# A change to a kernel

A Trainium2 kernel in raw Bass. Each change is traced through the code before it is run; then its result is given, and at the end why.

## The inputs

From the reference program:

~~~python
kernel_name = 'mk_adj_preln_d1_adj_r2_1c3452'
~~~

The reference program's inputs, by name, type and shape:

~~~text
x: float32 [2048, 256]
adj: int32 [2048, 2048]
nodemask: int32 [2048]
L0_gnn_h_target: float32 [2048, 256]
L0_gnn_ln1_scale: float32 [256]
L0_gnn_ln1_bias: float32 [256]
L0_gnn_Wq: float32 [256, 256]
L0_gnn_bq: float32 [256]
L0_gnn_Wk: float32 [256, 256]
L0_gnn_bk: float32 [256]
L0_gnn_Wv: float32 [256, 256]
L0_gnn_bv: float32 [256]
L0_gnn_Wo: float32 [256, 256]
L0_gnn_bo: float32 [256]
L0_gnn_ln2_scale: float32 [256]
L0_gnn_ln2_bias: float32 [256]
L0_gnn_W1: float32 [256, 1024]
L0_gnn_W2: float32 [1024, 256]
~~~

## The kernel

This version passes the check below. Parts that the changes do not touch are left out, as marked.

~~~python
from contextlib import ExitStack
import concourse.bass as bass
from concourse import mybir
F32 = mybir.dt.float32
F32R = mybir.dt.float32r
BF16 = mybir.dt.bfloat16
I32 = mybir.dt.int32
ACT = mybir.ActivationFunctionType
ALU = mybir.AluOpType
AX_X = mybir.AxisListType.X
P = 128
HEADS = 8
HD = 32
EPS = 1e-5
SAFE = 60.0
# ... lines 16 to 22 stand in the diff
def graph_attention(nc, x, adj, nodemask, h_target, ln1_scale, ln1_bias, Wq, bq, Wk, bk, Wv, bv, Wo, bo,
                    ln2_scale, ln2_bias, W1, W2, out):
    S, D = x.shape
    FF = W1.shape[1]
    NCH = S // CHUNK
    ST = S // P
    DC = D // P
    FC = FF // P
    GROUPS = D // P
    PER = P // HD
    PAIRS = PER // 2
    UG = ST * PAIRS
    UNITS = GROUPS * UG
    AUX = 3 * HD
    KROWS = AUX + 2
    QSCALE = float(HD) ** -0.5
    STACKS = 16 * 3 * PER
# ... lines 40 to 45 stand in the diff
    def add_index(g, i, pair):
        return g * OPS + max(ADDED.index(i) - 1, 0) * PAIRS + pair
    x_rows = x.rearrange("(n p) d -> p n d", p=P)
    ht_rows = h_target.rearrange("(n p) d -> p n d", p=P)
    out_rows = out.rearrange("(n p) d -> p n d", p=P)
    adj_rows = adj.rearrange("(n p) s -> n p s", p=P)
    ht_saved = nc.dram_tensor("ht_saved", [S, D], F32).ap()
    hts_rows = ht_saved.rearrange("(n p) d -> p n d", p=P)
    ctx_saved = nc.dram_tensor("ctx_saved", [D, S], F32).ap()
    sums_saved = nc.dram_tensor("sums_saved", [HEADS, S], F32).ap()
    inverse_saved = nc.dram_tensor("inverse_saved", [HEADS, S], F32).ap()
    with ExitStack() as ctx:
        def sb(name, shape, dt, scope=ctx):
            return scope.enter_context(nc.sbuf_tensor(name, shape, dt))
        def sem(name):
            return ctx.enter_context(nc.semaphore(name))
        slot = [ctx.enter_context(nc.psum_tensor(f"slot{i}", [P, 2, CHUNK], F32)) for i in range(SLOTS)]
        acc = ctx.enter_context(nc.psum_tensor("acc", [P, 2, CHUNK], F32))
        side = ctx.enter_context(nc.psum_tensor("side", [P, 2, CHUNK], F32))
# ... lines 65 to 73 stand in the diff
        kbias = sb("kbias", [P, GROUPS], F32)
        qbias = sb("qbias", [P, GROUPS], F32)
        vmean = sb("vmean", [P, GROUPS], F32)
# ... lines 77 to 81 left out
        kmax = sb("kmax", [P, GROUPS], F32)
        nmax = sb("nmax", [P, GROUPS], F32)
        bound = sb("bound", [P, 1], F32)
# ... lines 85 to 92 stand in the diff
        early = att.enter_context(ExitStack())
        xs = sb("xs", [P, ST, D], F32, early)
        sb("even_halves", [P, 2, ST, CHUNK], BF16, early)
        w_raw = sb("w_raw", [P, 3, DC, D], F32, early)
        wk_hi = sb("wk_hi", [P, DC, D], F32R, early)
        wk_lo = sb("wk_lo", [P, DC, D], F32R, early)
# ... lines 99 to 104 left out
        qst = sb("qst", [P, 2, HEADS, CHUNK], F32R, att)
        maskT = sb("maskT", [P, 2, ST, CHUNK], BF16, att)
        rows = sb("rows", [P, TILES, D], F32, att)
        with ExitStack() as parts:
            late_hi = sb("late_hi", [P, DC, CHUNK], F32R, parts)
            late_lo = sb("late_lo", [P, DC, CHUNK], F32R, parts)
# ... lines 111 to 117 stand in the diff
            proj_odd = sb("proj_odd", [P, GROUPS, CHUNK], F32, early2)
            proj_hi_odd = sb("proj_hi_odd", [P, GROUPS, CHUNK], F32, early2)
            rT_hi = sb("rT_hi", [P, DC, CHUNK], F32R, early2)
            rT_lo = sb("rT_lo", [P, DC, CHUNK], F32R, early2)
            rows_first = sb("rows_first", [P, TILES, D], F32, early2)
            node_row = sb("node_row", [P, S], BF16, early2)
# ... lines 124 to 126 left out
            shift_s = sb("shift_s", [P, ST, 1], F32, early2)
        probs = sb("probs", [P, RING, 2, CHUNK], F32, att)
        psum2 = sb("added", [P, PAIRS, 2, CHUNK], F32, att)
# ... lines 130 to 141 stand in the diff
        g_lo = sb("g_lo", [P, FC, CHUNK], F32R, ffn)
        dT = sb("dT", [P, DC, CHUNK], F32, ffn)
        cT = sb("cT", [P, DC, CHUNK], F32, ffn)
        cT_hi = sb("cT_hi", [P, DC, CHUNK], F32R, ffn)
        cT_lo = sb("cT_lo", [P, DC, CHUNK], F32R, ffn)
        mean_part = sb("mean_part", [P, DC, CHUNK], F32, ffn)
# ... lines 148 to 166 left out
        w1_lo = sb("w1_lo", [P, DC, FF], F32R, ffn)
        w2_hi = sb("w2_hi", [P, FC, D], F32R, ffn)
        w2_lo = sb("w2_lo", [P, FC, D], F32R, ffn)
        sb("odd_mask", [P, ST, CHUNK], BF16, ffn)
        w1_raw = sb("w1_raw", [P, DC, FF], F32, ffn)
        w2_raw = w1_raw[:].rearrange("p c n -> p (c n)").rearrange("p (f d) -> p f d", f=FC)
# ... lines 173 to 178 stand in the diff
        pool_made = sem("pool_made")
        keys_oned = sem("keys_oned")
# ... lines 181 to 194 left out
        k_projected = sem("k_projected")
# ... lines 196 to 199 left out
        k_stacked = sem("k_stacked")
# ... lines 201 to 203 left out
        k_norm_max = sem("k_norm_max")
# ... lines 205 to 211 left out
        projected = sem("projected")
# ... lines 213 to 216 left out
        stacked = sem("stacked")
        q_zeroed = sem("q_zeroed")
# ... lines 219 to 227 left out
        q_copied = sem("q_copied")
        max_adj_in = sem("max_adj_in")
        max_tested = sem("max_tested")
        max_scored = sem("max_scored")
        max_masked = sem("max_masked")
        max_taken = sem("max_taken")
        max_col = sem("max_col")
        max_turned = sem("max_turned")
        max_split = sem("max_split")
        max_stacked = sem("max_stacked")
        scored = sem("scored")
        masked = sem("masked")
        exped = sem("exped")
        used = sem("used")
        added = sem("added")
        context_done = sem("context_done")
        closed = sem("closed")
        evacuated = sem("evacuated")
        saved = sem("saved")
# ... lines 247 to 275 left out
        gate = {n: sem(f"gate_{n}") for n in ("sp", "pool", "dve", "pe")}
# ... lines 277 to 317 left out
        def cols(c):
            return bass.ds(c * CHUNK, CHUNK)
# ... lines 320 to 330 left out
        KBUF = [(proj, proj_hi), (proj_odd, proj_hi_odd)]
        qst_flat = qst[:].rearrange("p b h t -> p (b h) t")
        mask_flat = maskT[:].rearrange("p b i t -> p (b i) t")
        def qpart(c):
            return (1 - c % 2) * HEADS
        @block.sync
        def _(sp):
            def after(semaphore, value):
                sp.wait_ge(semaphore, value)
                sp.sem_inc(gate["sp"], 1)
            def turn_mask(c, t, par):
                after(adj_in, 16 * (c * TILES + t + 1))
                if isinstance(c, int) and c == 0:
                    dst = mask_flat[:, 0:ST, t * P:(t + 1) * P]
                else:
                    dst = mask_flat[:, bass.ds(par * ST, ST), t * P:(t + 1) * P]
                sp.dma_start_transpose(dst, adj_raw[:]).then_inc(mask_turned, 16)
            def keep_rows(src, c):
                after(norm_t, (c + 1) * LN_STEPS)
                sp.dma_start(hts_rows[:, of_chunk(c), :], src[:]).then_inc(ht_kept, 16)
            def stack_queries(c):
                after(split_lo, c + 1)
                base = HEADS if isinstance(c, int) else sp.snap(qpart(c))
                for j in range(PER):
                    for part in range(3):
# ... lines 356 to 358 left out
                        sp.dma_start(qst_flat[HD * part:HD * part + HD, heads, :].bitcast(F32),
                                     src[HD * j:HD * j + HD, :, :]).then_inc(stacked, 16)
                heads = slice(base, base + HEADS) if isinstance(c, int) else bass.ds(base, HEADS)
                dst = qst_flat[AUX:KROWS, heads, :].bitcast(F32).rearrange("r h t -> r (h t)")
                sp.dma_start(dst.rearrange("r (k z) -> r k z", z=ZROW),
                             zeros[:, None, :].to_broadcast([2, HEADS * CHUNK // ZROW, ZROW])
                             ).then_inc(q_zeroed, 16)
            def load_flag():
                return sp.value_load(flag[0:1, 0:1], min_val=0, max_val=1)
            def find_maximum(c, general):
# ... lines 369 to 380 stand in the diff
                    for t in range(TILES):
                        for part in range(2):
                            sp.dma_start(
                                qst_flat[AUX + part:AUX + part + 1, bass.ds(qpart(c), HEADS),
                                         t * P:(t + 1) * P].bitcast(F32),
                                mrow[t * HEADS:(t + 1) * HEADS, part, :].bitcast(F32)).then_inc(max_stacked, 16)
                with sp.Else():
                    sp.sem_inc(q_copied, 16 * (HEADS // 2))
# ... lines 389 to 397 stand in the diff
                sp.wait_ge(inverted, INV * (part + 1))
                sp.dma_start(packed(inverse_saved, part), sums[:, places(part)]).then_inc(inverses_out, 16)
# ... lines 400 to 412 left out
            for c in range(NCH):
                turn_mask(0, c, 0)
                sp.wait_ge(k_split_lo, c + 1)
                whole, hi = KBUF[c % 2]
                for j in range(PER):
                    for part in range(3):
                        src = whole if part == 1 else hi
                        sp.dma_start(kst[HD * part:HD * part + HD, j::PER, c * CHUNK:(c + 1) * CHUNK].bitcast(F32),
                                     src[HD * j:HD * j + HD, :, :]).then_inc(k_stacked, 16)
            keep_rows(rows_first, 0)
            stack_queries(0)
            sp.sem_inc(saved, 32)
            sp.wait_ge(flag_ready, 2)
            general = load_flag()
            sp.sem_inc(flag_read, 1)
            find_maximum(0, general)
            def front(c):
                after(norms, c)
                after(max_turned, c)
                sp.dma_start(rows[:], ht_rows[:, of_chunk(c), :]).then_inc(rows_in, 16)
# ... lines 433 to 440 stand in the diff
            with sp.Fori(0, NCH - 1) as c:
                front(c + 1)
                save_context(c, 0)
                turn_mask(c + 1, 3, (c + 1) % 2)
# ... lines 445 to 452 stand in the diff
            sp.wait_ge(norms, NCH)
            sp.wait_ge(ht_kept, 16 * NCH)
            sp.wait_ge(mask_turned, 16 * TILES * NCH)
            sp.wait_ge(scored, c * UNITS + 1)
            sp.wait_ge(masked, c * UNITS + SLOTS + 1)
            sp.dma_start(wo_raw[:], Wo.rearrange("(c p) n -> p c n", p=P)).then_inc(w3_in, 16)
            sp.dma_start(w1_raw[:], W1.rearrange("(c p) n -> p c n", p=P)).then_inc(w3_in, 16)
            sp.wait_ge(saved, 32 * (c * GROUPS + 1))
# ... lines 461 to 497 left out
        def _(pool):
            def after(semaphore, value):
                pool.wait_ge(semaphore, value)
                pool.sem_inc(gate["pool"], 1)
            def load_adj(c, t, first=False):
                if not first:
                    after(mask_turned, 16 * (c * TILES + t))
                pool.dma_start(adj_raw[:], adj_rows[bass.ds(c * TILES + t, 1)].rearrange("o p s -> (o p) s")
                               ).then_inc(adj_in, 16)
# ... lines 507 to 523 left out
            for c in range(NCH):
# ... lines 525 to 531 left out
                if c:
                    whole, hi = KBUF[(c - 1) % 2]
# ... lines 534 to 538 left out
            whole, hi = KBUF[(NCH - 1) % 2]
            pool.wait_ge(k_split_hi, NCH)
            nc.gpsimd.tensor_tensor(whole[:].bitcast(F32R), whole[:], hi[:], ALU.subtract).then_inc(k_split_lo, 1)
            def turned_lo(c, hi, lo):
                pool.wait_ge(hi_ready, c + 1)
                nc.gpsimd.tensor_tensor(lo, turned_full, hi.bitcast(F32), ALU.subtract).then_inc(lo_ready, 1)
            def queries_lo(c):
                pool.wait_ge(squared, c + 1)
                pool.wait_ge(split_hi, c + 1)
                nc.gpsimd.tensor_tensor(proj[:].bitcast(F32R), proj[:], proj_hi[:], ALU.subtract
# ... lines 549 to 562 stand in the diff
            pool.wait_ge(flag_ready, 2)
            general = pool.value_load(flag[0:1, 0:1], min_val=0, max_val=1)
            pool.sem_inc(flag_read, 1)
            after(mask_turned, 16 * TILES)
            find_maximum(0, general)
            def add_up(c, g, i, pair):
# ... lines 569 to 571 left out
                pool.wait_ge(exped, c * UNITS + (g * ST + i) * PAIRS + pair + 1)
                if i == ADDED[1]:
                    after(closed, c * GROUPS + g + 1)
                    nc.gpsimd.tensor_tensor(psum2[:, pair], at(ADDED[0]), at(i), ALU.add).then_inc(added, 1)
                else:
                    after(added, k - PAIRS + 1 + 1)
                    nc.gpsimd.tensor_tensor(psum2[:, pair], psum2[:, pair], at(i), ALU.add).then_inc(added, 1)
# ... lines 579 to 586 stand in the diff
                    for i in ADDED[1:]:
                        for pair in range(PAIRS):
                            add_up(c, g, i, pair)
                        if (g, i) in todo:
                            todo[g, i]()
            def weight_lo(k):
                dst, src, hi = ((wo_lo, wo_raw[:], wo_hi), (w1_lo, w1_raw[:], w1_hi), (w2_lo, w2_raw, w2_hi))[k]
                pool.wait_ge(w3_hi, k + 1)
                nc.gpsimd.tensor_tensor(dst[:], src, hi[:].bitcast(F32), ALU.subtract).then_inc(w3_lo, 1)
            pool.sem_inc(added, 1)
            with pool.Fori(0, NCH - 1) as c:
                chunk(c, False)
                after(flag_ready, 2 * (c + 1) + 2)
                general = pool.value_load(flag[0:1, 0:1], min_val=0, max_val=1)
# ... lines 601 to 640 left out
        def _(act):
# ... lines 642 to 654 left out
            def source_out(c):
                whole, hi = KBUF[c % 2]
# ... lines 657 to 667 left out
            for c in range(NCH):
# ... lines 669 to 677 left out
                nc.scalar.copy(rT_hi[:], turned_full).then_inc(k_hi, 1)
            source_out(NCH - 1)
            def queries_affine(c, hi, first=False):
                act.wait_ge(turned, c + 1)
                if first:
                    act.wait_ge(k_lo, NCH)
                    act.wait_ge(v_projected, NCH)
                else:
                    act.wait_ge(ht_kept, 16 * (c + 1))
                    act.wait_ge(stacked, STACKS * c)
                    act.wait_ge(max_stacked, 16 * 2 * TILES * c)
                affine(side, affine_out)
# ... lines 690 to 696 stand in the diff
                    nc.scalar.activation(proj[:, g, :], side[:, g, :], ACT.Identity, bias=qbias[:, g:g + 1],
                                         scale=QSCALE).then_inc(proj_out, 1)
            def queries_split(c):
                act.wait_ge(proj_out, GROUPS * (c + 1))
                act.wait_ge(lo_ready, c + 1)
                nc.scalar.activation(squares_late, proj[:], ACT.Square).then_inc(squared, 1)
                nc.scalar.copy(proj_hi[:].bitcast(F32R), proj[:]).then_inc(split_hi, 1)
            queries_affine(0, rT_hi[:], first=True)
            queries_out(0, first=True)
            queries_split(0)
            act.wait_ge(vmean_done, 1)
            nc.scalar.mul(vmean[:], acc[:, 0, 0:GROUPS], 1.0 / S).then_inc(vmean_ready, 1)
            act.wait_ge(vmean_ready, 1)
            act.sem_inc(evacuated, 2)
# ... lines 711 to 718 stand in the diff
                nc.scalar.copy(dst[:], src).then_inc(w3_hi, 1)
# ... lines 720 to 739 stand in the diff
            def context_hi(c):
                act.wait_ge(divided, 4 * (c + 1))
                nc.scalar.copy(cT_hi[:], cT[:]).then_inc(c_hi, 1)
            def turned_y(c):
                act.wait_ge(y_turned, c + 1)
                nc.scalar.copy(yT_hi[:], side[:]).then_inc(y_hi, 1)
# ... lines 746 to 760 left out
                gelu(c)
                turned_y(c + 1)
# ... lines 763 to 771 stand in the diff
                layer_stats(dve, xs[:, ts], stats_s[:, ts], moments_s[:, 0, ts], rstd_s[:, 0, ts], HALF, norm_a,
                            half * per)
                nc.vector.scalar_tensor_tensor(out=shift_s[:, ts], in0=moments_s[:, 0, ts, 0:1], scalar=-1.0,
                                               in1=rstd_s[:, 0, ts], op0=ALU.mult, op1=ALU.mult).then_inc(norm_a, 1)
            def second_norm(half):
                ts = slice(half * HALF, (half + 1) * HALF)
                per = stat_steps(HALF) + HALF
                dve.wait_ge(rectified, HALF * (half + 1))
# ... lines 780 to 803 left out
            def test_mask(c, t):
                dve.wait_ge(mask_turned, 16 * (c * TILES + t + 1))
                if isinstance(c, int) and c == 0:
                    m = mask_flat[:, 0:ST, t * P:(t + 1) * P]
                else:
                    m = mask_flat[:, bass.ds((c % 2) * ST, ST), t * P:(t + 1) * P]
                nc.vector.tensor_scalar(m, m, 0.0, None, ALU.is_equal).then_inc(mask_tested, 1)
# ... lines 811 to 821 left out
            def target_bound(c):
                dve.wait_ge(norms, c + 1)
                nc.vector.tensor_reduce(nmax[:], side[:], AX_X, ALU.max).then_inc(norm_max, 1)
                dve.wait_ge(norm_max, 2 * c + 1)
                nc.vector.tensor_tensor(nmax[:], nmax[:], kmax[:], ALU.mult).then_inc(norm_max, 1)
                dve.wait_ge(norm_max, 2 * c + 2)
                nc.vector.tensor_reduce(bound[:], nmax[:], AX_X, ALU.max).then_inc(bound_col, 1)
            def decide(c, first=False):
                dve.wait_ge(bound_row, c + 1)
                nc.vector.tensor_reduce(bound1[:], side[0:1, 0, 0:P], AX_X, ALU.max).then_inc(flag_ready, 1)
                dve.wait_ge(flag_ready, 2 * c + 1)
                if not first:
                    dve.wait_ge(flag_read, 4 * c)
                nc.vector.tensor_scalar(flag[:], bound1[:], SAFE * SAFE, None, ALU.is_gt).then_inc(flag_ready, 1)
            def load_flag(c):
                dve.wait_ge(flag_ready, 2 * c + 2)
                dve.sem_inc(gate["dve"], 1)
                general = dve.value_load(flag[0:1, 0:1], min_val=0, max_val=1)
                dve.sem_inc(flag_read, 1)
                return general
# ... lines 842 to 872 stand in the diff
                    dve.wait_ge(max_col, 2 * c + 2)
                    nc.vector.tensor_copy(mrow[:, 0, :], mneg).then_inc(max_split, 1)
                    dve.wait_ge(max_split, 2 * c + 1)
# ... lines 876 to 882 stand in the diff
                    dve.sem_inc(max_split, 2)
            target_bound(0)
            decide(0, first=True)
            dve.sem_inc(masked, SLOTS)
            general = load_flag(0)
            find_maximum(0, general)
            def invert(part):
# ... lines 890 to 892 left out
                nc.vector.tensor_scalar(no_edge[:, at], sums[:, at], 0.0, None, ALU.is_equal).then_inc(inverted, 1)
                dve.wait_ge(inverted, base + 1)
                nc.vector.tensor_tensor(sums[:, at], sums[:, at], no_edge[:, at], ALU.add).then_inc(inverted, 1)
                dve.wait_ge(inverted, base + 2)
                nc.vector.reciprocal(sums[:, at], sums[:, at]).then_inc(inverted, 1)
                dve.wait_ge(inverted, base + 3)
                nc.vector.scalar_tensor_tensor(out=sums[:, at], in0=no_edge[:, at], scalar=1.0, in1=sums[:, at],
                                               op0=ALU.is_lt, op1=ALU.mult).then_inc(inverted, 1)
            def ring_free(c, u):
                if u >= RING:
                    return c * UNITS + u - RING + 1
                before = u + (UNITS - 1 - u) // RING * RING
                return c * UNITS + before + 1 - UNITS
            def chunk(c, last):
                n = c + 1
                flagged = []
# ... lines 909 to 916 stand in the diff
                        todo[u]()
                    i = u % UG // PAIRS
                    if u == 0:
                        dve.wait_ge(mask_tested, TILES * (c + 1))
                    dve.wait_ge(scored, c * UNITS + u + 1)
                    dve.wait_ge(used, ring_free(c, u) + RING)
                    k = [add_index(g, j, pr) + 1 for g in range(GROUPS) for j in ADDED for pr in range(PAIRS)
                         if (g * ST + j) * PAIRS + pr <= u - RING]
                    dve.wait_ge(added, c * ADDS + (k[-1] if k else 0) + 1)
# ... lines 926 to 987 left out
        def _(pe):
            def turn(dst, src, t0, signal):
                for t in range(TILES):
# ... lines 991 to 998 stand in the diff
                                   hi[:, d, :], lo[:, d, :], d == 0, d == DC - 1)
                mm.then_inc(signal, 1)
            def take_norms(squares, signal):
                for g in range(GROUPS):
                    mm = pe.matmul(side[:, g, :], headsum[:], squares[:, g, :], start=True, stop=True)
                mm.then_inc(signal, 1)
            def turn_source(c):
                half = c * TILES // HALF
                pe.wait_ge(norm_b, half * (stat_steps(HALF) + HALF) + stat_steps(HALF)
# ... lines 1008 to 1011 left out
            pe.wait_ge(pool_made, 4 + PER)
            turn_source(0)
            pe.wait_ge(w_lo_ready, 3)
            for c in range(NCH):
                if c + 1 < NCH:
                    turn_source(c + 1)
# ... lines 1018 to 1024 stand in the diff
                    for d in range(DC):
                        ts = slice(t * P, (t + 1) * P)
                        mm = three(pe.matmul, acc4[:, t, :], rT_hi[:, d, ts], rT_lo[:, d, ts],
                                   wv_hi[:, d, :], wv_lo[:, d, :], d == 0, d == DC - 1)
# ... lines 1029 to 1051 stand in the diff
                for i in range(ST):
                    mm = pe.matmul(acc[:, 0, g:g + 1], V[:, i, g * P:(g + 1) * P], ones[:, 0:1],
                                   start=(i == 0), stop=(i == ST - 1))
            mm.then_inc(vmean_done, 1)
            bound_to_row(0)
            pe.sem_inc(used, RING)
            pe.sem_inc(closed, 1)
            def load_flag(c):
                pe.wait_ge(flag_ready, 2 * c + 2)
                pe.sem_inc(gate["pe"], 1)
                general = pe.value_load(flag[0:1, 0:1], min_val=0, max_val=1)
                pe.sem_inc(flag_read, 1)
# ... lines 1064 to 1083 stand in the diff
                    pe.sem_inc(max_scored, TILES * HEADS * 2)
                    pe.sem_inc(max_turned, 1)
            general = load_flag(0)
            find_maximum(0, general)
            def scores(c, u):
                g, i, pair = u // UG, u % UG // PAIRS, u % PAIRS
                pe.wait_ge(masked, c * UNITS + u + 1)
                for k in range(2):
                    h = g * PER + 2 * pair + k
                    mm = pe.matmul(slot[u % SLOTS][:, k, :], kst[0:KROWS, h, i * P:(i + 1) * P],
                                   qst_flat[0:KROWS, bass.ds(qpart(c) + h, 1), :].rearrange("p o t -> p (o t)"),
                                   start=True, stop=True)
                mm.then_inc(scored, 1)
            def context(c, g, i):
# ... lines 1098 to 1101 left out
                for j in range(PER):
                    h = g * PER + j
                    mm = pe.matmul(acc[HD * j:HD * j + HD, 0, :], V[:, i, h * HD:(h + 1) * HD],
# ... lines 1105 to 1109 left out
            def add_sums(c, g, i):
                u = (g * ST + i) * PAIRS
                first = i == TAKEN[0]
                if first:
                    pe.wait_ge(evacuated, 2 * (c * GROUPS + g) + 2)
                for j in range(PER):
                    mm = pe.matmul(acc[HD * j:HD * j + HD, 1, :], ones[:], probs[:, (u + j // 2) % RING, j % 2, :],
                                   start=first, stop=False)
                mm.then_inc(used, PAIRS)
            def close(c, g):
                pe.wait_ge(added, c * ADDS + (g + 1) * OPS + 1)
                for j in range(PER):
# ... lines 1122 to 1156 stand in the diff
                pe.wait_ge(c_lo, c + 1)
                for t in range(TILES):
                    ts = slice(t * P, (t + 1) * P)
                    for d in range(DC):
                        mm = three(pe.matmul, side4[:, t, :], cT_hi[:, d, ts], cT_lo[:, d, ts],
                                   wo_hi[:, d, :], wo_lo[:, d, :], d == 0, d == DC - 1)
                mm.then_inc(attended, 1)
# ... lines 1164 to 1166 left out
            def widen(c, first=False):
                pe.wait_ge(y_lo, c + 1)
                for f in range(FC):
# ... lines 1170 to 1172 left out
                    for d in range(DC):
                        mm = three(pe.matmul, slot[f % 2][:, f // 2 % 2, :], w1_hi[:, d, fs], w1_lo[:, d, fs],
                                   yT_hi[:, d, :], yT_lo[:, d, :], d == 0, d == DC - 1)
                    mm.then_inc(ff1, 1)
            def narrow(c, first=False):
# ... lines 1178 to 1180 left out
                for t in range(TILES):
                    ts = slice(t * P, (t + 1) * P)
                    for f in range(FC):
                        mm = three(pe.matmul, acc4[:, t, :], g_hi[:, f, ts], g_lo[:, f, ts],
# ... lines 1185 to 1218 left out
~~~

## The check

Each version is built for the chip and then run in the instruction-level simulator with its race detector on. The run must end, and the outputs must be finite and agree with the reference within bounds. A version can fail by a data race, a semaphore race, a deadlock, NaN or inf, wrong values, a read of memory that it has not written, or a refusal by the build. The simulator fills memory that was never written with NaN and refuses most reads of bytes that still belong to an earlier tile.

## Change 1, to the kernel above

~~~diff
--- before.py
+++ after.py
@@ -16,7 +16,7 @@
 MASKED = -(2.0 ** 100)
 CHUNK = 512
 TILES = CHUNK // P
-RING = 7
+RING = 8
 SLOTS = 2
 RSQRT_GUESS = 0x5F3759DF
 NEWTON = 3
@@ -40,6 +40,7 @@
     HALF = ST // 2
     ZROW = 64
     ADDED = [0, 1, 3, 6, 8, 11, 13]
+    AHEAD = SLOTS + 2
     TAKEN = [i for i in range(ST) if i not in ADDED]
     OPS = (len(ADDED) - 1) * PAIRS
     ADDS = GROUPS * OPS
@@ -65,9 +66,9 @@
         side4 = side[:].rearrange("p a (b c) -> p (a b) c", c=D)
         acc4 = acc[:].rearrange("p a (b c) -> p (a b) c", c=D)
         ident = sb("ident", [P, P], F32)
+        zeros = ident[0:2, P - ZROW:P]
         ones = sb("ones", [P, HD], F32)
         headsum = sb("headsum", [P, P], BF16)
-        zeros = sb("zeros", [2, ZROW], F32)
         gamma1 = sb("gamma1", [P, DC], F32)
         beta1 = sb("beta1", [P, DC], F32)
         nodes = sb("nodes", [P, ST], F32)
@@ -85,8 +86,7 @@
         bound1 = sb("bound1", [1, 1], F32)
         flag = sb("flag", [1, 1], I32)
         mcol = sb("mcol", [P, TILES * HEADS], F32)
-        sums = sb("sums", [P, HEADS * S // P], F32)
-        no_edge = sb("no_edge", [P, HEADS * S // P], F32)
+        mpart = sb("mpart", [P, TILES * HEADS, 2], F32)
         att = ctx.enter_context(ExitStack())
         kst = sb("kst", [P, HEADS, S], F32R, att)
         V = sb("V", [P, ST, D], F32, att)
@@ -111,7 +111,7 @@
         proj = sb("proj", [P, GROUPS, CHUNK], F32, att)
         proj_hi = sb("proj_hi", [P, GROUPS, CHUNK], F32, att)
         adj_raw = sb("adj_raw", [P, S], BF16, att)
-        evac = sb("evac", [P, 2, CHUNK], F32, att)
+        evac = sb("evac", [P, CHUNK], F32, att)
         wq_hi = sb("wq_hi", [P, DC, D], F32R, att)
         wq_lo = sb("wq_lo", [P, DC, D], F32R, att)
         with ExitStack() as early2:
@@ -130,12 +130,10 @@
         turned_full = rows[:].rearrange("p t d -> p (t d)").rearrange("p (d t) -> p d t", d=DC)
         squares_late = turned_full.bitcast(BF16).rearrange("p d t -> p (d t)")[:, 0:GROUPS * CHUNK].rearrange(
             "p (g t) -> p g t", g=GROUPS)
-        squares_early = evac[:].bitcast(BF16).rearrange("p d t -> p (d t)")[:, 0:GROUPS * CHUNK].rearrange(
-            "p (g t) -> p g t", g=GROUPS)
+        squares_early = evac[:].bitcast(BF16).rearrange("p (g t) -> p g t", g=GROUPS)
         mneg = proj[0:TILES * HEADS, 0, 0:P]
         mrow = proj[0:TILES * HEADS, 1, 0:2 * P].bitcast(F32R).rearrange("p (a t) -> p a t", a=2)
-        mpart = evac[:, 0, 0:2 * TILES * HEADS].rearrange("p (a b) -> p a b", b=2)
-        qcopy = [probs[:, k] for k in range(HEADS // 2)]
+        qcopy = [turned_full, proj_hi[:]]
         att.close()
         ffn = ctx.enter_context(ExitStack())
         g_hi = sb("g_hi", [P, FC, CHUNK], F32R, ffn)
@@ -173,6 +171,8 @@
         wo_raw = sb("wo_raw", [P, DC, D], F32, ffn)
         wo_hi = sb("wo_hi", [P, DC, D], F32R, ffn)
         wo_lo = sb("wo_lo", [P, DC, D], F32R, ffn)
+        sums = sb("sums", [P, HEADS * S // P], F32, ffn)
+        no_edge = sb("no_edge", [P, HEADS * S // P], F32, ffn)
         params_in = sem("params_in")
         nodes_in = sem("nodes_in")
         consts = sem("consts")
@@ -369,12 +369,11 @@
                 with sp.If(general):
                     after(stacked, STACKS * (c + 1))
                     after(norms, c + 1)
-                    after(used, c * UNITS + RING)
-                    after(added, c * ADDS + 1)
-                    if isinstance(c, int):
-                        sp.wait_ge(k_stacked, STACKS * NCH)
                     for k in range(HEADS // 2):
-                        sp.dma_start(qcopy[k][0:AUX], qst_flat[0:AUX, bass.ds(qpart(c) + 2 * k, 2), :].bitcast(F32)
+                        if k > 1:
+                            after(max_masked, (c * HEADS // 2 + k - 1) * TILES * PAIRS * 2)
+                        sp.dma_start(qcopy[k % 2][0:AUX],
+                                     qst_flat[0:AUX, bass.ds(qpart(c) + 2 * k, 2), :].bitcast(F32)
                                      ).then_inc(q_copied, 16)
                     after(max_split, 2 * c + 2)
                     after(q_zeroed, 16 * (c + 1))
@@ -389,9 +388,10 @@
                     sp.sem_inc(max_stacked, 16 * 2 * TILES)
             def save_context(c, g):
                 G = c * GROUPS + g
+                after(evacuated, 2 * (G + 1) + 1)
+                sp.dma_start(ctx_saved[g * P:(g + 1) * P, cols(c)], evac[:]).then_inc(saved, 16)
                 after(evacuated, 2 * (G + 1) + 2)
-                sp.dma_start(ctx_saved[g * P:(g + 1) * P, cols(c)], evac[:, 0, :]).then_inc(saved, 16)
-                sp.dma_start(sums_saved[g * PER:(g + 1) * PER, cols(c)], evac[0:P:HD, 1, :]).then_inc(saved, 16)
+                sp.dma_start(sums_saved[g * PER:(g + 1) * PER, cols(c)], evac[0:P:HD, :]).then_inc(saved, 16)
             def load_sums(part):
                 sp.dma_start(sums[:, places(part)], packed(sums_saved, part)).then_inc(sums_in, 16)
             def store_inverses(part):
@@ -433,8 +433,8 @@
                 after(mask_tested, 4 * c)
                 after(masked, (c - 1) * UNITS + SLOTS + 1)
                 turn_mask(c, 0, c % 2)
+                keep_rows(rows, c)
                 turn_mask(c, 1, c % 2)
-                keep_rows(rows, c)
                 turn_mask(c, 2, c % 2)
                 after(scored, (c - 1) * UNITS + 1)
                 stack_queries(c)
@@ -445,8 +445,8 @@
                 after(flag_ready, 2 * (c + 1) + 2)
                 general = load_flag()
                 sp.sem_inc(flag_read, 1)
+                find_maximum(c + 1, general)
                 save_context(c, 1)
-                find_maximum(c + 1, general)
             c = NCH - 1
             sp.wait_ge(stacked, STACKS * NCH)
             sp.wait_ge(max_stacked, 16 * 2 * TILES * NCH)
@@ -549,14 +549,15 @@
                                         ).then_inc(split_lo, 1)
             def find_maximum(c, general):
                 with pool.If(general):
-                    for t in range(TILES):
-                        if t:
-                            after(max_taken, (c * TILES + t) * 2 * HEADS)
-                        pool.dma_start(adj_raw[:], adj_rows[bass.ds(c * TILES + t, 1)].rearrange(
-                            "o p s -> (o p) s")).then_inc(max_adj_in, 16)
-                    after(max_taken, (c + 1) * TILES * 2 * HEADS)
+                    for k in range(HEADS // 2):
+                        for t in range(TILES):
+                            if k or t:
+                                after(max_masked, ((c * HEADS // 2 + k) * TILES + t) * 2 * 2)
+                            pool.dma_start(adj_raw[:], adj_rows[bass.ds(c * TILES + t, 1)].rearrange(
+                                "o p s -> (o p) s")).then_inc(max_adj_in, 16)
+                    after(max_masked, (c + 1) * TILES * 2 * HEADS)
                 with pool.Else():
-                    pool.sem_inc(max_adj_in, 16 * TILES)
+                    pool.sem_inc(max_adj_in, 16 * TILES * HEADS // 2)
             pool.wait_ge(v_projected, NCH)
             turned_lo(0, rT_hi[:], rT_lo[:])
             queries_lo(0)
@@ -579,8 +580,8 @@
             def chunk(c, last):
                 todo = {
                     (0, 1): lambda: load_adj(c + 1, 0), (0, 6): lambda: load_adj(c + 1, 1),
-                    (0, 11): lambda: load_adj(c + 1, 2), (0, 13): lambda: turned_lo(c + 1, late_hi[:], late_lo[:]),
-                    (1, 6): lambda: queries_lo(c + 1), (1, 8): lambda: load_adj(c + 1, 3)}
+                    (0, 8): lambda: turned_lo(c + 1, late_hi[:], late_lo[:]), (0, 11): lambda: load_adj(c + 1, 2),
+                    (0, 13): lambda: queries_lo(c + 1), (1, 3): lambda: load_adj(c + 1, 3)}
                 if last:
                     todo = {(0, 6): lambda: weight_lo(0), (0, 11): lambda: weight_lo(1), (1, 11): lambda: weight_lo(2)}
                 for g in range(GROUPS):
@@ -690,7 +691,7 @@
                 act.wait_ge(affine_out, DC * (c + 1))
                 nc.scalar.copy(hi, turned_full).then_inc(hi_ready, 1)
             def queries_out(c, first=False):
-                act.wait_ge(projected, c + 1)
+                act.wait_ge(projected, GROUPS * (c + 1))
                 if first:
                     act.wait_ge(k_stacked, STACKS * NCH)
                 for g in range(GROUPS):
@@ -711,8 +712,12 @@
             def evacuate(c, g, b):
                 G = c * GROUPS + g
                 act.wait_ge(closed if b else context_done, G + 2 if b else G + 1)
-                act.wait_ge(saved, 32 * G + 32)
-                nc.scalar.copy(evac[:, b, :], acc[:, b, :]).then_inc(evacuated, 1)
+                act.wait_ge(saved, 16 * (2 * G + b) + 32)
+                nc.scalar.copy(evac[:], acc[:, b, :]).then_inc(evacuated, 1)
+            def exponentials(c, u):
+                act.wait_ge(masked, c * UNITS + u + 1 + SLOTS)
+                r = probs[:, u % RING]
+                nc.scalar.activation(r, r, ACT.Exp).then_inc(exped, 1)
             def weight_hi(k):
                 dst, src = ((wo_hi, wo_raw[:]), (w1_hi, w1_raw[:]), (w2_hi, w2_raw))[k]
                 act.wait_ge(w3_in, 32 if k < 2 else 48)
@@ -720,20 +725,22 @@
             def chunk(c, last):
                 n = c + 1
                 todo = {
-                    24: lambda: queries_affine(n, late_hi[:]), 36: lambda: queries_out(n), 38: lambda: queries_split(n)}
+                    15: lambda: queries_affine(n, late_hi[:]), 27: lambda: queries_out(n), 29: lambda: queries_split(n)}
                 if last:
                     todo = {10: lambda: weight_hi(0), 16: lambda: weight_hi(1), 50: lambda: weight_hi(2)}
-                for g in range(GROUPS - 1):
-                    todo[(g + 1) * UG + 2] = lambda: evacuate(c, g, 0)
-                    todo[(g + 1) * UG + 5] = lambda: evacuate(c, g, 1)
-                for u in range(UNITS):
+                for g in range(GROUPS):
+                    todo[(g + 1) * UG + 2] = lambda g=g: evacuate(c, g, 0)
+                    todo[(g + 1) * UG + 4] = lambda g=g: evacuate(c, g, 1)
+                for u in range(AHEAD, UNITS + AHEAD):
                     if u in todo:
                         todo[u]()
-                    act.wait_ge(masked, c * UNITS + u + 1 + SLOTS)
-                    r = probs[:, u % RING]
-                    nc.scalar.activation(r, r, ACT.Exp).then_inc(exped, 1)
-                evacuate(c, GROUPS - 1, 0)
+                    if u < UNITS:
+                        exponentials(c, u)
+                    elif not last:
+                        exponentials(n, u - UNITS)
                 evacuate(c, GROUPS - 1, 1)
+            for u in range(AHEAD):
+                exponentials(0, u)
             with act.Fori(0, NCH - 1) as c:
                 chunk(c, False)
             chunk(NCH - 1, True)
@@ -763,9 +770,8 @@
             gelu(NCH - 1)
         @block.vector
         def _(dve):
-            nc.vector.memset(zeros[:], 0.0).then_inc(k_norm_max, 1)
             nc.vector.memset(kmax[:], 0.0).then_inc(k_norm_max, 1)
-            MADE = 2
+            MADE = 1
             def first_norm(half):
                 ts = slice(half * HALF, (half + 1) * HALF)
                 per = stat_steps(HALF) + 1
@@ -842,31 +848,31 @@
             def find_maximum(c, general):
                 with dve.If(general):
                     dve.wait_ge(stacked, STACKS * (c + 1))
-                    dve.wait_ge(saved, 32 * (c * GROUPS + 1))
-                    k = 0
-                    for t in range(TILES):
-                        dve.wait_ge(max_adj_in, 16 * (c * TILES + t + 1))
-                        nc.vector.tensor_scalar(adj_raw[:], adj_raw[:], 0.0, None, ALU.is_equal
-                                                ).then_inc(max_tested, 1)
-                        dve.wait_ge(max_tested, c * TILES + t + 1)
-                        for h in range(HEADS):
-                            for half in range(2):
-                                step = c * TILES * HEADS * 2 + k
-                                dve.wait_ge(max_scored, step + 1)
-                                if k:
-                                    dve.wait_ge(max_taken, step)
-                                nc.vector.scalar_tensor_tensor(
-                                    out=proj[:].rearrange("p a t -> p (a t)"),
-                                    in0=adj_raw[:, half * 2 * CHUNK:(half + 1) * 2 * CHUNK], scalar=MASKED,
-                                    in1=side[:].rearrange("p a t -> p (a t)"), op0=ALU.mult,
-                                    op1=ALU.add).then_inc(max_masked, 1)
-                                dve.wait_ge(max_masked, step + 1)
-                                nc.vector.tensor_reduce(mpart[:, t * HEADS + h, half:half + 1],
-                                                        proj[:].rearrange("p a t -> p (a t)"), AX_X, ALU.max
-                                                        ).then_inc(max_taken, 1)
-                                k += 1
+                    n = 0
+                    for k in range(HEADS // 2):
+                        for t in range(TILES):
+                            dve.wait_ge(max_adj_in, 16 * ((c * HEADS // 2 + k) * TILES + t + 1))
+                            nc.vector.tensor_scalar(adj_raw[:], adj_raw[:], 0.0, None, ALU.is_equal
+                                                    ).then_inc(max_tested, 1)
+                            dve.wait_ge(max_tested, (c * HEADS // 2 + k) * TILES + t + 1)
+                            for h in (2 * k, 2 * k + 1):
+                                for half in range(2):
+                                    step = c * TILES * HEADS * 2 + n
+                                    dve.wait_ge(max_scored, step + 1)
+                                    if n:
+                                        dve.wait_ge(max_taken, step)
+                                    nc.vector.scalar_tensor_tensor(
+                                        out=proj[:].rearrange("p a t -> p (a t)"),
+                                        in0=adj_raw[:, half * 2 * CHUNK:(half + 1) * 2 * CHUNK], scalar=MASKED,
+                                        in1=side[:].rearrange("p a t -> p (a t)"), op0=ALU.mult,
+                                        op1=ALU.add).then_inc(max_masked, 1)
+                                    dve.wait_ge(max_masked, step + 1)
+                                    nc.vector.tensor_reduce(mpart[:, t * HEADS + h, half:half + 1],
+                                                            proj[:].rearrange("p a t -> p (a t)"), AX_X, ALU.max
+                                                            ).then_inc(max_taken, 1)
+                                    n += 1
                     dve.wait_ge(max_taken, (c + 1) * TILES * HEADS * 2)
-                    nc.vector.tensor_reduce(mcol[:], mpart, AX_X, ALU.max).then_inc(max_col, 1)
+                    nc.vector.tensor_reduce(mcol[:], mpart[:], AX_X, ALU.max).then_inc(max_col, 1)
                     dve.wait_ge(max_turned, c + 1)
                     nc.vector.tensor_scalar(mneg, side[0:TILES * HEADS, 0, 0:P], -1.0, None, ALU.mult
                                             ).then_inc(max_col, 1)
@@ -876,7 +882,7 @@
                     nc.vector.tensor_tensor(mrow[:, 1, :], mneg, mrow[:, 0, :].bitcast(F32), ALU.subtract
                                             ).then_inc(max_split, 1)
                 with dve.Else():
-                    dve.sem_inc(max_tested, TILES)
+                    dve.sem_inc(max_tested, TILES * HEADS // 2)
                     dve.sem_inc(max_masked, TILES * HEADS * 2)
                     dve.sem_inc(max_taken, TILES * HEADS * 2)
                     dve.sem_inc(max_col, 2)
@@ -909,8 +915,8 @@
                 todo = {20: lambda: invert(0)} if last else {
                     6: lambda: target_norm(rows, n),
                     8: lambda: layer_apply(rows, moments, rstd, TILES, norm_t),
-                    14: lambda: test_mask(n, 0), 28: lambda: test_mask(n, 1), 41: lambda: target_bound(n),
-                    44: lambda: test_mask(n, 2), 46: lambda: decide(n), 56: lambda: test_mask(n, 3),
+                    16: lambda: test_mask(n, 0), 24: lambda: test_mask(n, 1), 36: lambda: target_bound(n),
+                    40: lambda: test_mask(n, 2), 42: lambda: decide(n), 54: lambda: test_mask(n, 3),
                     60: lambda: flagged.append(load_flag(n))}
                 for u in range(UNITS):
                     if u in todo:
@@ -991,8 +997,8 @@
                     for d in range(DC):
                         mm = pe.transpose(dst[:, d, t * P:(t + 1) * P], src[:, t0 + t, d * P:(d + 1) * P], ident[:])
                 mm.then_inc(signal, 1)
-            def project(dst, w_hi, w_lo, hi, lo, signal):
-                for g in range(GROUPS):
+            def project(dst, w_hi, w_lo, hi, lo, signal, groups):
+                for g in groups:
                     for d in range(DC):
                         out_cols = slice(g * P, (g + 1) * P)
                         mm = three(pe.matmul, dst[:, g, :], w_hi[:, d, out_cols], w_lo[:, d, out_cols],
@@ -1018,7 +1024,7 @@
                 pe.wait_ge(k_lo, c + 1)
                 if c:
                     pe.wait_ge(k_out, GROUPS * c)
-                project(slot[1], wk_hi, wk_lo, rT_hi, rT_lo, k_projected)
+                project(slot[1], wk_hi, wk_lo, rT_hi, rT_lo, k_projected, range(GROUPS))
                 if c:
                     pe.wait_ge(v_ready, c)
                 for t in range(TILES):
@@ -1029,23 +1035,24 @@
                 mm.then_inc(v_projected, 1)
                 pe.wait_ge(k_squared, c + 1)
                 if c:
-                    pe.wait_ge(k_norm_max, 4 + 2 * c - 1)
+                    pe.wait_ge(k_norm_max, 3 + 2 * c - 1)
                 take_norms(squares_early, k_norms)
             def turn_target(c, src):
                 pe.wait_ge(norm_t, (c + 1) * LN_STEPS)
                 turn(side, src, 0, turned)
-            def project_target(c, hi, lo):
+            def project_target(c, hi, lo, g):
                 pe.wait_ge(lo_ready, c + 1)
-                project(side, wq_hi, wq_lo, hi, lo, projected)
+                project(side, wq_hi, wq_lo, hi, lo, projected, [g])
             def target_norms(c):
                 pe.wait_ge(squared, c + 1)
                 take_norms(squares_late, norms)
             def bound_to_row(c):
                 pe.wait_ge(bound_col, c + 1)
                 pe.transpose(side[0:1, 0, 0:P], bound[:], ident[:]).then_inc(bound_row, 1)
-            pe.wait_ge(k_norm_max, 4 + 2 * NCH - 1)
+            pe.wait_ge(k_norm_max, 3 + 2 * NCH - 1)
             turn_target(0, rows_first)
-            project_target(0, rT_hi, rT_lo)
+            for g in range(GROUPS):
+                project_target(0, rT_hi, rT_lo, g)
             target_norms(0)
             pe.wait_ge(v_ready, NCH)
             for g in range(GROUPS):
@@ -1064,20 +1071,21 @@
                 return general
             def find_maximum(c, general):
                 with pe.If(general):
-                    pe.wait_ge(q_copied, 16 * (HEADS // 2) * (c + 1))
-                    k = 0
-                    for t in range(TILES):
-                        for h in range(HEADS):
-                            for half in range(2):
-                                step = c * TILES * HEADS * 2 + k
-                                if k:
-                                    pe.wait_ge(max_masked, step)
-                                for b in range(2):
-                                    s0 = (2 * half + b) * CHUNK
-                                    mm = pe.matmul(side[:, b, :], qcopy[h // 2][0:AUX, h % 2, t * P:(t + 1) * P],
-                                                   kst[0:AUX, h, s0:s0 + CHUNK].bitcast(F32), start=True, stop=True)
-                                mm.then_inc(max_scored, 1)
-                                k += 1
+                    n = 0
+                    for k in range(HEADS // 2):
+                        pe.wait_ge(q_copied, 16 * (HEADS // 2 * c + k + 1))
+                        for t in range(TILES):
+                            for h in range(2):
+                                for half in range(2):
+                                    if n:
+                                        pe.wait_ge(max_masked, c * TILES * HEADS * 2 + n)
+                                    for b in range(2):
+                                        s0 = (2 * half + b) * CHUNK
+                                        mm = pe.matmul(side[:, b, :], qcopy[k % 2][0:AUX, h, t * P:(t + 1) * P],
+                                                       kst[0:AUX, 2 * k + h, s0:s0 + CHUNK].bitcast(F32),
+                                                       start=True, stop=True)
+                                    mm.then_inc(max_scored, 1)
+                                    n += 1
                     pe.wait_ge(max_col, 2 * c + 1)
                     pe.transpose(side[0:TILES * HEADS, 0, 0:P], mcol[:], ident[:]).then_inc(max_turned, 1)
                 with pe.Else():
@@ -1122,35 +1130,39 @@
                     mm = pe.matmul(acc[HD * j:HD * j + HD, 1, :], ones[:], psum2[:, j // 2, j % 2, :],
                                    start=False, stop=True)
                 mm.then_inc(closed, 1)
+            def queries_ready(c):
+                pe.wait_ge(stacked, STACKS * (c + 1))
+                pe.wait_ge(q_zeroed, 16 * (c + 1))
+                pe.wait_ge(max_stacked, 16 * 2 * TILES * (c + 1))
             def chunk(c, last):
                 n = c + 1
                 todo = {} if last else {
-                    20: lambda: turn_target(n, rows), 30: lambda: project_target(n, late_hi, late_lo),
-                    40: lambda: target_norms(n), 44: lambda: bound_to_row(n)}
-                pe.wait_ge(stacked, STACKS * (c + 1))
-                pe.wait_ge(q_zeroed, 16 * (c + 1))
-                pe.wait_ge(max_stacked, 16 * 2 * TILES * (c + 1))
-                for u in range(-SLOTS, UNITS + 2):
+                    12: lambda: turn_target(n, rows), 22: lambda: project_target(n, late_hi, late_lo, 0),
+                    24: lambda: project_target(n, late_hi, late_lo, 1), 34: lambda: target_norms(n),
+                    38: lambda: bound_to_row(n), 60: lambda: find_maximum(n, load_flag(n)),
+                    61: lambda: queries_ready(n)}
+                for u in range(UNITS):
                     if u in todo:
                         todo[u]()
-                    if u + SLOTS < UNITS:
-                        scores(c, u + SLOTS)
-                    k = u // PAIRS - 1
-                    if k < 0:
-                        continue
+                    if u + AHEAD < UNITS:
+                        scores(c, u + AHEAD)
+                    elif not last:
+                        scores(n, u + AHEAD - UNITS)
+                    k = u // PAIRS
                     if u % PAIRS == 0:
                         context(c, k // ST, k % ST)
                     elif k % ST not in ADDED:
                         add_sums(c, k // ST, k % ST)
-                    if u > UG and u % UG == 2:
-                        close(c, u // UG - 1)
+                    if u == UG:
+                        close(c, 0)
                 close(c, GROUPS - 1)
             pe.wait_ge(keys_oned, 1)
             pe.wait_ge(k_stacked, STACKS * NCH)
+            queries_ready(0)
+            for u in range(AHEAD):
+                scores(0, u)
             with pe.Fori(0, NCH - 1) as c:
                 chunk(c, False)
-                general = load_flag(c + 1)
-                find_maximum(c + 1, general)
             chunk(NCH - 1, True)
             pe.wait_ge(w3_lo, 3)
             def attend(c):
~~~

### Trace

1. The hunks, in order.
 - RING goes 7→8, so `probs` goes 28→32 KiB per partition. AHEAD = 4 is new.
 - `zeros` becomes rows 0–1, columns 64–127 of `ident`. `mpart` gets its own tensor. `sums` and `no_edge` move into the `ffn` scope. `evac` halves to one [P, 512] buffer.
 - `qcopy` shrinks from four `probs` slots to `[turned_full, proj_hi[:]]`.
 - `find_maximum` on all engines is reordered into head pairs k, touching q_copied, max_adj_in, max_tested, max_masked and max_scored.
 - `save_context` uses `evac` twice, with one wait on evacuated per half. `keep_rows` moves forward, and `find_maximum` goes before `save_context(c, 1)`.
 - The pool, ACT and DVE todo positions move. `projected` counts per group. ACT and PE run AHEAD units early and cross the chunk edge. The k_norm_max constants drop by one.
 - PE gets `queries_ready`, and its flag load and `find_maximum` move into todo 60.

2. Sizes: CHUNK 512, TILES 4, PAIRS 2, HEADS 8. `half * 2 * CHUNK` with two halves gives S = 2048, so ST 16 and NCH 4. The unpacking of two 512-wide groups into `side` gives GROUPS 2. UG = 32, UNITS = 64, OPS = 12.

3. Is `zeros` really zero? Rows 0 and 1 of an identity have their ones in columns 0 and 1, so columns 64–127 hold zeros. `ident` exists before PE's first transpose (`pe.wait_ge(pool_made, 4 + PER)`), and `stack_queries` waits on split_lo, which descends from it. The removed memset was one k_norm_max increment, and MADE, `3 + 2 * c - 1` and `3 + 2 * NCH - 1` each fall by one. This closes.

4. Ring of 8. For u < 8, `before = u + 56`, the previous chunk's last user of that slot. For u ≥ 8 the value is c*64+u-7. Both name the slot's previous occupant. DVE unit 40 needs add (1,1), which needs `closed` for group 0. PE closes at u = 32, having issued scores only through 36, so no cycle appears.

5. `evac` single buffer. With G = 0, half 0 waits saved ≥ 32 and half 1 waits saved ≥ 48, so the first store has landed before the overwrite. Each store waits its own evacuated count (3, then 4). Can ACT at 36 hang? SP reaches `save_context(c, 0)` after `stack_queries(c + 1)`, which needs pool (0,13) and ACT 29, both earlier. ACT's 66 comes inside the loop to 67, and half 1 follows the loop. This closes.

6. Query preparation for n = c + 1.
 - DVE applies the layer at 8, PE turns at 12, ACT does affine at 15, and pool makes lo after add i = 8 (exped 17).
 - PE projects at 22 and 24, and ACT reads out at 27 after projected ≥ 2(n+1).
 - ACT splits at 29, PE takes norms at 34, DVE bounds at 36, PE transposes at 38, and DVE decides at 42.
 - Each producer precedes its consumer even with PE four scores ahead. `late_hi` leaves scope before `proj` is allocated and may share its bytes; waiting for both groups before writing `proj` covers that too.

7. `qcopy` reuse. For k = 2, SP waits max_masked ≥ (4c + 1)*16, which means all 16 steps of k = 0 are finished. The rows buffer is free after norms, and `front` later waits max_turned. The overwrites close.

8. The q_copied count: can a wait be met by the wrong DMA? SP issues k = 0 and k = 1 with nothing between them, each adding 16. PE now waits `16 * (HEADS // 2 * c + k + 1)`, so 16 for c = 0, k = 0. The Trainium skill's DMA page warns that two DMAs in flight on one semaphore can fill such a count before the first has landed. The old code waited for all 64. This is a semaphore fault, but only under `If(general)`. Whether the drawn inputs set the flag is not shown.

9. PE across the chunk edge. The loop is
 `if u in todo: todo[u]()`, then `if u + AHEAD < UNITS: scores(c, u + AHEAD)`, `elif not last: scores(n, u + AHEAD - UNITS)`.
 - At u = 0 it scores unit 4. At u = 32 it scores 36. At u = 59 it scores 63.
 - At u = 60, 64 < 64 is false, so it issues `scores(n, 0)`.
 - At u = 61, 62 and 63 it issues scores(n, 1), (n, 2) and (n, 3).
 Todo 60 is `find_maximum(n, load_flag(n))`. Todo 61 is `queries_ready(n)`. The first score of chunk n is therefore issued one iteration before the waits on stacked, q_zeroed and max_stacked.

10. Does anything else order `scores(n, 0)` after the query DMAs? It reads `qst_flat[0:KROWS, ...]`, that is rows 0–97 of heads 0 and 1 in chunk n's half.
 - Rows 0–95 are written by the `stack_queries(n)` DMAs (stacked), rows 96–97 by the zero DMA (q_zeroed).
 - Its own wait is masked ≥ 64n + 1, which with the initial 2 means DVE unit 62 of chunk c is done.
 - `load_flag(n)` waits flag_ready 2n+2, descending from bound, norms and squared. That chain branches off before split_lo, so it reaches none of these DMAs.
 - DVE's and pool's unit waits (scored, used, added, exped) do not include stacked. ACT's `act.wait_ge(stacked, STACKS * c)` covers earlier chunks only.

11. An indirect path remains. DVE's `test_mask(n, 3)` at 54 waits mask_turned for tile 3, which SP issues after `stack_queries(n)` and `save_context(c, 0)`. That is issue order on one queue. The Trainium skill's DMA page says completion is not FIFO per issuing engine and that a completion semaphore is the ordering available. The mask transpose's completion is therefore not taken here to show that the stacked or zero DMAs have landed.

12. The general branch is no better for this read. There PE is ordered after stacked through SP and q_copied. But the rows 96–97 `max_stacked` DMAs come after max_turned and max_split, while PE goes straight from its max_turned transpose to `scores(n, 0)`. Those writes are unordered with the read in that branch too.

13. Chunk 0 itself is safe: `queries_ready(0)` stands before its four early scores. The fault starts at c = 0, u = 60, for chunk 1. A deadlock there is not indicated: DVE's units through 63 had their scores issued by u = 59, so DVE can reach its own `find_maximum`.

14. Left open: the place of `sums` and `no_edge` over the attention buffers depends on omitted allocations (lines 148–166), and no finding rests on it.

15. Weighing. The unordered read in step 10 occurs in both branches and on every schedule, because no completion wait separates the `qst` DMA writes from the matmul. The q_copied fault would come earlier in the run, but only if the flag is set. The forecast is a data race on `qst` at the first score of chunk 1.

Verdict before the run: it fails with a data race (chance of passing: 9 in 100).

### Result

The version passed the check.

## Why change 1 passed

A near version deadlocked:

~~~text
DeadlockException: Deadlock detected!
simulate(): machine quiescent with 22 timeline(s) still parked — deadlock:
  Core 0: ACT waits for SP, SP waits for PL, PL waits for ACT.
  The program has branches, so an instruction said to be still to come may never run.
  Core 0: ACT is stuck at I-1678 (TensorCopy, kernel.py:716): saved (Sem170) is 32 and must be >= 48. SP I-401 (DMACopy, kernel.py:392) would add 16, but comes 6 instructions after I-379, where SP is stuck; 7 more instructions would add to it.
[cut]
~~~

From that version to this one:

~~~diff
--- before.py
+++ after.py
@@ -441,6 +441,6 @@
             with sp.Fori(0, NCH - 1) as c:
                 front(c + 1)
+                save_context(c, 0)
                 turn_mask(c + 1, 3, (c + 1) % 2)
-                save_context(c, 0)
                 after(flag_ready, 2 * (c + 1) + 2)
                 general = load_flag()
~~~

The tightest place is the single `evac` buffer. ACT's second half of group 0, `evacuate(c, g, 1)` at u = 36, now waits `16 * (2 * G + b) + 32` = 48 for c = 0. That needs SP to have stored the first half.

In the loop, `save_context(c, 0)` stands ahead of `turn_mask(c + 1, 3, (c + 1) % 2)`. The work before it needs only earlier events: adjacency tiles up to 2, loaded by pool at (0, 11), and `stack_queries`, fed by pool (0, 13) and ACT 29.

The near version swapped the two lines, and its message shows the cycle. ACT is stuck with `saved` at 32, needing 48. SP waits for pool, by the code likely at tile 3's `adj_in`. Pool loads tile 3 only after its (1, 3) adds, whose second pair needs `exped` 40, while ACT stopped at 36. The rule comes from the code's waits and the message.

The early `scores(n, 0)` drew no report. A likely reason is SP's queue: query DMAs, then the tile 3 transpose, whose `mask_turned` gates `test_mask(n, 3)`, `masked` and that matmul. The run does not say whether the detector counts that order. The DMA page says queue order is not completion order, but also that each engine's increment lands only after every earlier write from that SDMA engine.

The trace in hindsight. Step 15 went wrong, on ground laid in step 11. Step 11 found the path through "`test_mask(n, 3)` at 54", then dismissed it because completion is "not FIFO per issuing engine". That is the page's rule for the chip; step 15 assumed, without evidence, that it is the detector's rule too. Step 15 then called the race present "in both branches and on every schedule". The printed path itself shows the query DMAs issued well before the transpose that gates the read, so certainty was not earned.

Steps 8 and 12 name faults under `If(general)`: the shared `q_copied` count, and `scores(n, 0)` ahead of the `max_stacked` wait in `queries_ready(n)`. The passing version has both on paper. Nothing printed shows whether that branch was taken, either for chunk 0, where the `q_copied` fault could already occur, or for a later chunk, so the pass neither confirms nor clears them.

Step 5 rightly closed the wait at ACT 36, but did not say that tile 3's load at pool (1, 3) makes the SP order essential. Step 6 miscounts slightly: `exped` 17 is the wait of the first pair of i = 8, and pool's `turned_lo` runs after the second pair, which needs 18; the order it found still holds.

To carry over. When two buffer halves become one, follow the new store wait through every earlier instruction on the issuing queue to see whether any needs the waiting engine. Keep a page's rule about DMA completion on the chip apart from a forecast of what the simulator's detector reports.
